# A change to a kernel

A Trainium2 kernel in raw Bass. Each change is traced through the code before it is run; then its result is given, and at the end why.

## The inputs

From the reference program:

~~~python
kernel_name = 'mk_decoder_postln_d1_seqx_r2_cdb7c6'
~~~

The reference program's inputs, by name, type and shape:

~~~text
x: float32 [4, 1024, 512]
ctx_1024: float32 [4, 1024, 512]
L0_attn_wq: float32 [512, 512]
L0_attn_bq: float32 [512]
L0_attn_wk: float32 [512, 512]
L0_attn_bk: float32 [512]
L0_attn_wv: float32 [512, 512]
L0_attn_bv: float32 [512]
L0_attn_wo: float32 [512, 512]
L0_attn_bo: float32 [512]
L0_attn_pw1: float32 [3, 256, 512]
L0_attn_pb1: float32 [3, 256]
L0_attn_pw2: float32 [3, 16, 256]
L0_attn_pb2: float32 [3, 16]
L0_attn_sw1: float32 [256, 512]
L0_attn_sb1: float32 [256]
L0_attn_sw2: float32 [3, 256]
L0_attn_sb2: float32 [3]
L0_xattn_W_Q: float32 [16, 512, 32]
L0_xattn_W_K: float32 [16, 512, 32]
L0_xattn_W_V: float32 [16, 512, 32]
L0_xattn_g_w: float32 [512, 512]
L0_xattn_g_b: float32 [512]
L0_xattn_out_w: float32 [512, 512]
L0_xattn_out_b: float32 [512]
L0_ffn_clip_x: float32 [1]
L0_ffn_clip_down: float32 [1]
L0_ffn_w_gate: float32 [1408, 512]
L0_ffn_w_up: float32 [1408, 512]
L0_ffn_w_down: float32 [512, 1408]
~~~

## The kernel

This version passes the check below. Parts that the changes do not touch are left out, as marked.

~~~python
from contextlib import ExitStack
import numpy as np
import concourse.bass as bass
from concourse import mybir
F32 = mybir.dt.float32
F16 = mybir.dt.float16
BF16 = mybir.dt.bfloat16
ALU = mybir.AluOpType
ACT = mybir.ActivationFunctionType
AXX = mybir.AxisListType.X
P = 128
B, L, D, H, HD = 4, 1024, 512, 16, 32
NT = L // P
I = 1408
IT = I // P
XS = 16.0
WS = 1024.0
US = 1.0 / (XS * WS)
# ... lines 19 to 21 left out
LNP = float(np.log(64.0))
MAGIC = 12582912.0
QMAX = 127.0
SWAP = [i ^ 1 for i in range(32)]
class Queue:
    def __init__(self, sem):
        self.sem, self.n, self.items, self.seen = sem, 0, [], {}
    def wait(self, *tokens):
        need = {}
        for t in tokens:
            if t is not None:
                need[id(t[0])] = max(need.get(id(t[0]), (0, None))[0], t[1]), t[0]
        for k, (v, s) in need.items():
            if self.seen.get(k, 0) < v:
                self.seen[k] = v
                self.items.append(("wait", s, v))
    def run(self, fn, *tokens, inc=True):
        self.wait(*tokens)
        self.items.append(("do", fn, inc))
        if inc:
            self.n += 1
        return (self.sem, self.n)
    def dma(self, dsem, fn, *tokens):
        self.wait(*tokens)
        dsem.n += 16
        self.items.append(("dma", fn, dsem.sem))
        return (dsem.sem, dsem.n)
    def emit(self, eng):
        for it in self.items:
            if it[0] == "wait":
                eng.wait_ge(it[1], it[2])
            elif it[0] == "do":
                ins = it[1](eng)
                if it[2]:
                    ins.then_inc(self.sem, 1)
            else:
                it[1](eng).then_inc(it[2], 16)
class DSem:
    def __init__(self, sem):
        self.sem, self.n = sem, 0
    @property
    def last(self):
# ... lines 64 to 75 stand in the diff
        self.ctx = ExitStack()
        self.pe, self.act, self.dve, self.pool, self.sp = (
            Queue(self.sem(n)) for n in ("pe", "act", "dve", "pool", "sp"))
        self.ndma = 0
    def sem(self, n):
        return self.ctx.enter_context(self.nc.semaphore(f"{self.name}_{n}"))
    def dsem(self):
        self.ndma += 1
        return DSem(self.sem(f"d{self.ndma}"))
    def sb(self, n, shape, dt):
        return self.ctx.enter_context(self.nc.sbuf_tensor(f"{self.name}_{n}", shape, dt))
    def banks(self, n, k, dt=F32):
        return [self.ctx.enter_context(
            self.nc.psum_tensor(f"{self.name}_{n}{i}", [P, 512 if dt == F32 else 1024], dt)) for i in range(k)]
    def close(self, *last):
        self.sp.wait(*last)
        with self.nc.Block() as block:
            block.sync(self.sp.emit)
            block.scalar(self.act.emit)
            block.vector(self.dve.emit)
            block.gpsimd(self.pool.emit)
            block.tensor(self.pe.emit)
        self.ctx.close()
def spread(main, extra):
    done = 0
    for i, step in enumerate(main):
        step()
        upto = (i + 1) * len(extra) // len(main)
        while done < upto:
            extra[done]()
            done += 1
    for step in extra[done:]:
        step()
def timed(main, extra):
    extra = sorted(extra, key=lambda v: v[0])
    for i, step in enumerate(main):
        step()
        while extra and extra[0][0] <= i + 1:
            extra.pop(0)[1]()
    for _, step in extra:
        step()
def steps_of(gen, n):
    return [lambda: next(gen, None)] * n
def split_weight(ph, src, hi, lo, ready, scale):
    th = ph.act.run(lambda e: e.activation(hi, src, ACT.Copy, scale=scale), *ready)
    tl = ph.dve.run(lambda e: e.scalar_tensor_tensor(lo, src, scale, hi, ALU.mult, ALU.subtract), th)
    return th, tl
def norm_stats(ph, y, st, ag, col, ready):
    t = ph.dve.run(lambda e: e.bn_stats(st[:, col, :], y), *ready)
    return ph.dve.run(lambda e: e.bn_aggr(ag[:, col, :], st[:, col, :]), t)
def norm_scale(ph, ag, sd, rs, n, ready):
    t = ph.act.run(lambda e: e.activation(sd[:, 0:n], ag[:, 0:n, 1], ACT.Sqrt, bias=ph.eps[:, 0:1]), *ready)
    return ph.dve.run(lambda e: e.reciprocal(rs[:, 0:n], sd[:, 0:n]), t)
def load(ph, dst, src, *tokens):
    d = ph.dsem()
    return ph.sp.dma(d, lambda e: e.dma_start(dst, src), *tokens)
def set_eps(ph):
    ph.eps = ph.sb("eps", [P, 1], F32)
    ph.eps_t = ph.pool.run(lambda e: e.memset(ph.eps[:, :], EPS))
def attention_phase(nc, A, x1d):
    ph = Phase(nc, "a")
    pe, act, dve, pool, sp = ph.pe, ph.act, ph.dve, ph.pool, ph.sp
    sb = ph.sb
    set_eps(ph)
    stage = Ring([sb(f"stage{i}", [P, L], F32) for i in range(2)])
    xh, xl = sb("xh", [P, 4, L], F16), sb("xl", [P, 4, L], F16)
    Wh = {n: sb(f"{n}h", [P, 4, D], F16) for n in ("wq", "wk", "wv", "wo")}
    Wl = {n: sb(f"{n}l", [P, 4, D], F16) for n in ("wq", "wk", "wv", "wo")}
# ... lines 144 to 147 left out
    b2 = sb("b2", [1, 51], F32)
    bqk = sb("bqk", [P, 8], F32)
    bv, bo = sb("bv", [P, D], F32), sb("bo", [P, D], F32)
    jmask = sb("jmask", [P, 16], F32)
    identb = sb("identb", [P, P], BF16)
# ... lines 153 to 157 left out
    tmp = Ring([sb(f"tmp{i}", [P, 512], F32) for i in range(2)])
# ... lines 159 to 161 left out
    Vl = [sb(f"Vl{i}", [P, NT, D], F16) for i in range(2)]
    Pf = Ring([sb(f"P{i}", [P, 512], F32) for i in range(4)])
    Pr = Ring([(sb(f"Ph{i}", [P, 512], F16), sb(f"Pl{i}", [P, 512], F16)) for i in range(6)])
    Oh, Ol = sb("Oh", [P, 4, L], F16), sb("Ol", [P, 4, L], F16)
    osb = Ring([sb(f"osb{i}", [P, 4, P], F32) for i in range(2)])
# ... lines 167 to 170 left out
    xt = Ring([sb(f"xt{i}", [P, D], F32) for i in range(4)])
    st, ag = sb("st", [P, 4, 6], F32), sb("ag", [P, 4, 2], F32)
    sd, rs = sb("sd", [P, 4], F32), sb("rs", [P, 4], F32)
# ... lines 174 to 179 left out
    gsel, gsc = sb("gsel", [P, 16], F32), sb("gsc", [P, 4], F32)
    qsc, qbi = [sb(f"qsc{i}", [P, 4], F32) for i in range(2)], [sb(f"qbi{i}", [P, 4], F32) for i in range(2)]
    ST, MX, PJ = Ring(ph.banks("st", 3)), Ring(ph.banks("mx", 2)), Ring(ph.banks("pj", 1))
    OB = Ring(ph.banks("o", 2))
    xd = A["xT"]
    d_x = [ph.dsem() for _ in range(2)]
    wst = [Vhf[1][:, 0:4096].bitcast(F32).rearrange("p (a b) -> p a b", b=D),
           Vl[1][:, :, :].rearrange("p a b -> p (a b)").bitcast(F32).rearrange("p (a b) -> p a b", b=D)]
    t_w, t_x, small = {}, {}, []
    d_x = [ph.dsem() for _ in range(2)]
    def load_x(b, k, *tokens):
        i, x, free = stage.next()
        t_x[(b, k)] = (i, x, sp.dma(d_x[i], lambda e: e.dma_start(x[:, :], xd[b, k * P:(k + 1) * P, :]), *free, *tokens))
    def load_w(n, i, *tokens):
        return load(ph, wst[i], A[n].rearrange("(k p) o -> p k o", p=P), *tokens)
    def split_w(n, i, ld):
        t_w[n] = split_weight(ph, wst[i], Wh[n][:, :, :], Wl[n][:, :, :], [ld], WS)
    w1st = [t[:, :, :].rearrange("p a b -> p (a b)").bitcast(F32).rearrange("p (a b) -> p a b", b=L) for t in (Oh, Ol)]
    ld = load_w("wk", 0)
# ... lines 199 to 201 left out
    ld = load_w("wq", 1)
    t_w1 = [load(ph, w1st[i][:, :, c0:c1], A[n].rearrange("(k p) c -> p k c", p=P)[:, 2 * i:2 * i + 2, :])
            for i in range(2) for n, c0, c1 in (("sw1T", 0, 256), ("pw1T", 256, L))]
    for dst, src in ((sw2[:, :, :], A["sw2T"].rearrange("(k p) c -> p k c", p=P)),
                     (pw2[:, :, :], A["pw2T"].rearrange("(k p) c -> p k c", p=P)),
                     (b1[:, :], A["b1"]), (b2[:, :], A["b2"]), (bqk[:, :], A["bqk"]),
                     (bv[:, :], A["bv"].partition_broadcast(P)), (bo[:, :], A["bo"].partition_broadcast(P)),
                     (jmask[:, :], A["c_jmask"]), (identf[:, :], A["c_ident"]), (ones[:, :], A["c_ones"])):
# ... lines 210 to 212 left out
    tm = [load(ph, cm[i][:, 0:P], A[n]) for i, n in enumerate(("c_ident", "c_mqk", "c_mkq"))]
# ... lines 214 to 216 left out
    def split_x(b, k):
        def go():
            i, x, tx = t_x[(b, k)]
            th = act.run(lambda e: e.activation(xh[:, k, :], x[:, :], ACT.Copy, scale=XS), tx, *state["xfree"])
            tr = dve.run(lambda e: e.tensor_reduce(xm[:, k:k + 1], x[:, :], AXX, ALU.add), tx,
                         *state["xmT"].get(b - 1, []))
            tl = dve.run(lambda e: e.scalar_tensor_tensor(
                xl[:, k, :], x[:, :], XS, xh[:, k, :], ALU.mult, ALU.subtract), th)
            stage.release(i, tl)
            state["split"].setdefault(b, []).append(tl)
            state["xm"] = tr
# ... lines 228 to 256 left out
    def policy(b):
# ... lines 258 to 261 left out
        i, pb, free = MX.next()
# ... lines 263 to 269 left out
        p3 = pb[:, 0:16].rearrange("p (c n) -> p c n", n=2)
# ... lines 271 to 278 left out
        i, pb2, free = MX.next()
# ... lines 280 to 314 left out
        i, pb3, free = MX.next()
# ... lines 316 to 337 left out
        i, pb, free = PJ.next()
        tm = yield from mm3(pb[:, :], xh, xl, Wh["wv"], Wl["wv"],
                            [*free, *state["split"][b], *t_w["wv"]],
                            lambda u, v, k: (u[:, k, t * P:(t + 1) * P], v[:, k, :]))
# ... lines 342 to 354 left out
    d_stack = [[[ph.dsem() for _ in range(4)] for _ in range(2)] for _ in range(2)]
# ... lines 356 to 359 left out
        hi, lo = parts[n]
        i, pb, free = PJ.next()
        tm = yield from mm3(pb[:, :], Wh[w], Wl[w], xh, xl, [*free, *state["split"][b], *t_w[w]],
                            lambda p, q, k: (p[:, k, g * P:(g + 1) * P], q[:, k, hf * 512:(hf + 1) * 512]))
        ti, tb, tfree = tmp.next()
# ... lines 365 to 368 left out
        cs = slice(hf * 512, (hf + 1) * 512)
        th = act.run(lambda e: e.activation(hi[:, cs], pb[:, :], ACT.Identity, bias=bi, scale=sc), tm, *dep,
                     *state["qkfree"][n])
        t = act.run(lambda e: e.activation(tb[:, :], pb[:, :], ACT.Identity, bias=bi, scale=sc), *tfree)
        PJ.release(i, t)
        tl = pool.run(lambda e: e.tensor_tensor(lo[:, cs], tb[:, :], hi[:, cs], ALU.subtract), t,
                      *state["qkfree"][n])
# ... lines 376 to 380 left out
        for n, all_, rows in (("k", Ks, "hhl"), ("q", Qs, "hlh")):
# ... lines 382 to 402 left out
            def go():
                i, pb, free = MX.next()
                n = min(512, (qt + 1) * P - hf * 512)
                diag = qt // 4 == hf
                t = pe.run(lambda e: e.matmul(pb[:, 0:n], Qs[s][0:96, j, qt * P:(qt + 1) * P],
                                              Ks[s][0:96, j, hf * 512:hf * 512 + n], start=True, stop=not diag),
                           *free, state["stack"][(u, "k", j)], state["stack"][(u, "q", j)], inc=not diag)
                if diag:
                    t = pe.run(lambda e: e.matmul(pb[:, n - P:n], identb[:, :], mqk[:, :], start=False, stop=True),
                               *tc)
                col = (j * 8 + qt) * 2 + hf
                t = dve.run(lambda e: e.tensor_reduce(nm[:, col:col + 1], pb[:, 0:n], AXX, ALU.max), t,
                            *state["nfree"])
                MX.release(i, t)
                marks.append(t)
            return go
        def finish():
            t = dve.run(lambda e: e.tensor_reduce(
                nm2[:, :], nm[:, :].rearrange("p (a c) -> p a c", c=2), AXX, ALU.max), marks[-1], *state["nfree"])
            i, pb, free = MX.next()
            tm = pe.run(lambda e: e.transpose(pb[0:32, 0:P], nm2[:, :], identf[:, :]), t, *free, *small)
            ta = act.run(lambda e: e.activation(nmT[:, :], pb[0:32, 0:P], ACT.Copy, scale=-1.0, bias=LNP), tm,
                         *([state["neg"][u - 1]] if u else []))
            MX.release(i, ta)
            state["nfree"] = [tm]
            state["neg"][u] = sp.dma(d_neg, lambda e: e.dma_start(Qs[s][96:97, :, :], nmT[:, :]), ta)
# ... lines 429 to 434 left out
    d_neg = ph.dsem()
    held, fresh = [], []
# ... lines 437 to 441 left out
        box = {}
# ... lines 443 to 511 left out
        def step(n):
            def go():
                tick()
                first(*todo[n])
                if len(fresh) > LO:
                    fresh.pop(0)()
                if len(held) > PV:
                    held.pop(0)()
            return go
        return [step(n) for n in range(len(todo))]
    xres = A["x"]
    d_xt = [ph.dsem() for _ in range(4)]
    d_out = [ph.dsem() for _ in range(4)]
    def wo_half(b, qb):
        tiles = []
# ... lines 527 to 552 left out
    def qk(n, order="kq"):
# ... lines 554 to 560 left out
    def at(first, step, fns):
        return [(first + step * i, f) for i, f in enumerate(fns)]
# ... lines 563 to 594 left out
    for _ in range(8):
# ... lines 596 to 599 left out
def retention_phase(nc, A, x1d, x2d, amax):
    ph = Phase(nc, "r")
    pe, act, dve, pool, sp = ph.pe, ph.act, ph.dve, ph.pool, ph.sp
    sb = ph.sb
# ... lines 604 to 610 left out
    qd, kd, gC, blk = (sb(n, [P, 512], F32) for n in ("qd", "kd", "gC", "blk"))
# ... lines 612 to 621 left out
    S = sb("S", [P, NT, D], F32)
# ... lines 623 to 635 left out
    st, ag = sb("st", [P, 4, 6], F32), sb("ag", [P, 4, 2], F32)
    sd, rs = sb("sd", [P, 4], F32), sb("rs", [P, 4], F32)
    PJ, PQ = Ring(ph.banks("pj", 1)), Ring(ph.banks("pq", 1))
    TR = Ring(ph.banks("tr", 1))
# ... lines 640 to 645 left out
        i, w, free = wst.next()
# ... lines 647 to 667 left out
    d_ct = [ph.dsem() for _ in range(2)]
# ... lines 669 to 680 left out
        ci, cs, cfree = cst.next()
# ... lines 682 to 684 left out
    def kv_tile(b, t):
# ... lines 686 to 689 left out
        ci, cs, tl = ctx[(b, t)]
        hi_, (ch, cl), hfree = cth.next()
        th = act.run(lambda e: e.activation(ch[:, :, :], cs[:, :, :], ACT.Copy, scale=XS), tl, *hfree)
# ... lines 693 to 700 left out
        i, pb, free = PJ.next()
        tm = yield from mm3(pb[:, :], ch, cl, Wh["WK"], Wl["WK"], [*free, th, tlo, *t_w["WK"]],
                            lambda u, v, k: (u[:, k, :], v[:, k, :]))
        ai, a, afree = m1.next()
        bi, bb, bfree = m2.next()
        p3 = pb[:, :].rearrange("p (h d) -> p h d", d=HD)
# ... lines 707 to 714 left out
        t2 = dve.run(lambda e: e.tensor_tensor(bp[:, :, :, 1], pp[:, :, :, 0], sn, ALU.mult))
# ... lines 716 to 721 left out
        i, pb2, free = PJ.next()
        tm = yield from mm3(pb2[:, :], ch, cl, Wh["WV"], Wl["WV"], [*free, *t_w["WV"]],
                            lambda u, v, k: (u[:, k, :], v[:, k, :]))
# ... lines 725 to 729 left out
        ri, tr, rfree = TR.next()
# ... lines 731 to 736 left out
        th = act.run(lambda e: e.activation(kTh[:, :, ks], tr3, ACT.Copy), tt, *yfree)
# ... lines 738 to 744 left out
        ri, pb3, free = TR.next()
# ... lines 746 to 751 left out
        dst = S[:, n1, :] if t == 0 else kvm[:, :]
        tq = dve.run(lambda e: e.tensor_tensor(dst, pb3[:, :], blk[:, :], ALU.mult), tm2,
                     *(yfree if t == 0 else state["kvfree"]))
        TR.release(ri, tq)
        if t > 0:
            tq2 = pool.run(lambda e: e.tensor_tensor(S[:, n1, :], S[:, n0, :], gC[:, :], ALU.mult),
                           state["S"][(b, t)], *yfree, *c)
            tq = pool.run(lambda e: e.tensor_tensor(S[:, n1, :], S[:, n1, :], kvm[:, :], ALU.add), tq2, tq)
            state["kvfree"] = [tq]
        state["S"][(b, t + 1)] = tq
    d_xr = [ph.dsem() for _ in range(2)]
    d_yt = [ph.dsem() for _ in range(4)]
    d_out = [ph.dsem() for _ in range(4)]
    def xT_tile(b, hf, k):
        def go():
            r0 = b * L + hf * 512 + k * P
            xi, xr, xfree = xrow.next()
            tl = sp.dma(d_xr[xi], lambda e: e.dma_start(xr[:, :], x1d[r0:r0 + P, :]), *xfree)
            ri, tr, rfree = TR.next()
            for f in range(4):
                tt = pe.run(lambda e, f=f: e.transpose(tr[:, f * P:(f + 1) * P], xr[:, f * P:(f + 1) * P],
                                                       identf[:, :]), tl, *rfree, *c, inc=(f == 3))
            xrow.release(xi, tt)
            tr3 = tr[:, :].rearrange("p (g s) -> p g s", g=4)
            ks = slice(k * P, (k + 1) * P)
            th = act.run(lambda e: e.activation(xTh[:, :, ks], tr3, ACT.Copy, scale=XS), tt, *state["xTfree"])
            tl = dve.run(lambda e: e.scalar_tensor_tensor(xTl[:, :, ks], tr3, XS, xTh[:, :, ks],
                                                          ALU.mult, ALU.subtract), th, *state["xTfree"])
            TR.release(ri, tl)
            state["xT"] = tl
# ... lines 782 to 788 left out
    def group(b, hf, g):
        gs = slice(g * P, (g + 1) * P)
        ts = slice(hf * 512, (hf + 1) * 512)
        box = {}
        def query():
# ... lines 794 to 797 left out
            bi, bb, bfree = q2.next()
            t1 = dve.run(lambda e: e.stream_shuffle(shf[:, :], pb[:, :], SWAP), tm, *state["sfree"])
            t2 = dve.run(lambda e: e.tensor_tensor(a[:, :], pb[:, :], cosQ[:, ts], ALU.mult), *c, *afree)
            PQ.release(i, t2)
            t3 = pool.run(lambda e: e.tensor_tensor(bb[:, :], shf[:, :], sinQ[:, ts], ALU.mult), t1, *c, *bfree)
            state["sfree"] = [t3]
            tq = pool.run(lambda e: e.tensor_tensor(a[:, :], a[:, :], bb[:, :], ALU.add), t3, t2)
# ... lines 805 to 809 left out
            th = act.run(lambda e: e.activation(qh[:, :], a[:, :], ACT.Copy), tq, *state["qhfree"])
            box.update(ai=ai, a=a, th=th, di=di, dq=dq, td=td)
            yield
            tl = dve.run(lambda e: e.tensor_tensor(ql[:, :], a[:, :], qh[:, :], ALU.subtract), th, *state["qhfree"])
# ... lines 814 to 845 left out
        def retain(cc):
# ... lines 847 to 850 left out
            ai, a, ta, _ = box[cc]
            cs = slice(cc * P, (cc + 1) * P)
# ... lines 853 to 865 left out
            if cc == 3:
# ... lines 867 to 869 left out
                late.extend([[0, square], [1, stats], [3, scale], [4, product]])
        def square():
            box["sq"] = act.run(lambda e: e.activation(sq[:, :], box["rb"][:, :], ACT.Square), box["ret"],
                                *state["sqfree"])
        def stats():
            vi, vb, vfree = VB.next()
            for k in range(4):
                cs = slice(k * P, (k + 1) * P)
                tm = pe.run(lambda e, cs=cs: e.matmul(vb[:, cs], sq[:, cs], bones[:, :], start=True, stop=True),
                            box["sq"], *vfree, *c, inc=(k == 3))
            state["sqfree"] = [tm]
            v16 = vb[:, :].rearrange("p (n r) -> p n r", r=32)[:, :, 0]
            t = act.run(lambda e: e.activation(rv[:, 0, :], v16, ACT.Sqrt, bias=ph.eps[:, 0:1]), tm, ph.eps_t,
                        *state["rexfree"])
            VB.release(vi, t)
            t = dve.run(lambda e: e.reciprocal(rv[:, 1, :], rv[:, 0, :]), t)
            box["rex"] = dve.run(lambda e: e.tensor_scalar(
                rex[:, :].rearrange("p (n r) -> p n r", r=32),
                rv[:, 1, :].unsqueeze(2).broadcast_to([P, 16, 32]), XS, None, ALU.mult), t, *state["rexfree"])
        def scale():
            rb = box["rb"]
            vi, vb, vfree = VB.next()
            for k in range(4):
                cs = slice(k * P, (k + 1) * P)
                t = pe.run(lambda e, cs=cs: e.transpose(vb[:, cs], rex[:, cs], identf[:, :]), box["rex"], *vfree,
                           inc=(k == 3))
            state["rexfree"] = [t]
            tg = dve.run(lambda e: e.tensor_tensor(zt[:, :], box["ga"][:, :], vb[:, :], ALU.mult), t, box["gate"],
                         *state["ztfree"])
            VB.release(vi, tg)
            gate.release(box["gi"], tg)
            t = dve.run(lambda e: e.tensor_tensor(zt[:, :], rb[:, :], zt[:, :], ALU.mult), tg)
            RT.release(box["ri"], t)
            box["zt"] = t
        def product():
            th = act.run(lambda e: e.activation(zh[:, g, :], zt[:, :], ACT.Copy), box["zt"], *state["zfree"])
            tz = pool.run(lambda e: e.tensor_tensor(zl[:, g, :], zt[:, :], zh[:, g, :], ALU.subtract), th)
            state["ztfree"] = [tz]
            state["z"].setdefault((b, hf), []).append(tz)
# ... lines 909 to 911 left out
        return steps_of(query(), 4), steps_of(gating(), 3), core
    def out_half(b, hf):
        tiles = []
        def tile(k):
            r0 = b * L + hf * 512 + k * P
            while len(state["z"].get((b, hf), [])) < 4:
                tick()
            yi, y, yfree = yt.next()
            tl = sp.dma(d_yt[yi], lambda e: e.dma_start(y[:, :], x1d[r0:r0 + P, :]), *yfree)
            ty = pool.run(lambda e: e.tensor_tensor(y[:, :], y[:, :], ob[:, :], ALU.add), tl, *c)
            i, pb, free = PJ.next()
            tm = yield from mm3(pb[:, :], zh, zl, Wh["ow"], Wl["ow"], [*free, *state["z"][(b, hf)], *t_w["ow"]],
                                lambda u, v, kk: (u[:, kk, k * P:(k + 1) * P], v[:, kk, :]))
            state["zfree"] = [tm]
            ty = dve.run(lambda e: e.scalar_tensor_tensor(y[:, :], pb[:, :], US, y[:, :], ALU.mult, ALU.add),
                         tm, ty)
            PJ.release(i, ty)
            ts = norm_stats(ph, y[:, :], st, ag, k, [ty])
            tiles.append((yi, y, r0))
            if k == 3:
                tr = norm_scale(ph, ag, sd, rs, 4, [ts, ph.eps_t])
                for kk, (yi2, y2, r2) in enumerate(tiles):
                    tn = dve.run(lambda e, kk=kk, y2=y2: e.tensor_scalar(
                        y2[:, :], y2[:, :], ag[:, kk, 0:1], rs[:, kk:kk + 1], ALU.subtract, ALU.mult), tr)
                    to = sp.dma(d_out[yi2], lambda e, y2=y2, r2=r2: e.dma_start(x2d[r2:r2 + P, :], y2[:, :]), tn)
                    ta = dve.run(lambda e, y2=y2, r2=r2: e.tensor_reduce(
                        amax[:, r2 // P:r2 // P + 1], y2[:, :], AXX, ALU.max, apply_absolute_value=True), tn)
                    yt.release(yi2, to, ta)
        return [f for k in range(4) for f in steps_of(tile(k), 3)]
    def at(first, step, fns):
        return [(first + step * i, f) for i, f in enumerate(fns)]
    def kv(b, hf):
        return [f for t in range(4 * hf, 4 * hf + 4) for f in steps_of(kv_tile(b, t), KV)]
# ... lines 945 to 950 left out
    def made(n, part):
# ... lines 952 to 955 left out
            groups[n] = group(b, hf, n % 4)
        return groups[n][part]
    for f in made(0, 0) + made(0, 1):
        f()
    for h, (b, hf) in enumerate(halves):
        nxt = halves[h + 1] if h + 1 < len(halves) else None
        tiles = kv(*nxt) if nxt else []
        out = out_half(*halves[h - 1]) if h else []
        for g in range(4):
            n = 4 * h + g
            q0, g0 = (3.2, 5.6) if g == 3 else (0.6, 3.6)
            extra = at(q0, 0.8, made(n + 1, 0)[:3]) + at(q0 + 2.6, 0.1, made(n + 1, 0)[3:]) + at(g0, 0.8, made(n + 1, 1))
            mine = tiles[KV * g:KV * g + KV]
            if g == 0:
                extra += at(0.2, 0.48, mine) + at(5.2, 0.48, out[:6])
            elif g == 1:
                extra += at(0.2, 0.48, out[6:]) + at(3.2, 0.48, mine)
            else:
                extra += at(0.4, 0.78, mine)
            if g == 3 and nxt:
                extra += at(0.5, 0.6, [xT_tile(*nxt, k) for k in range(4)])
            main = [(lambda f=f: (tick(), f())) for f in made(n, 2)]
            timed(main, extra)
    for _ in range(8):
        tick()
    for f in out_half(*halves[-1]):
        f()
    ph.close(*[d.last for d in d_out])
def ffn_phase(nc, A, x2d, hd, amax, out):
    ph = Phase(nc, "f")
    pe, act, dve, pool, sp = ph.pe, ph.act, ph.dve, ph.pool, ph.sp
    sb = ph.sb
    set_eps(ph)
    NB, KEEP = B * L // 512, 5
# ... lines 990 to 1005 stand in the diff
    st, ag = sb("st", [P, 4, 6], F32), sb("ag", [P, 4, 2], F32)
# ... lines 1007 to 1055 stand in the diff
    def top(src, k, *ready):
        t = dve.run(lambda e: e.tensor_reduce(scr[:, 10 + k:11 + k], src, AXX, ALU.max), *ready)
        i, pb, free = PJ.next()
        t = pe.run(lambda e: e.transpose(pb[0:1, 0:P], scr[:, 10 + k:11 + k], identf[:, :]), t, *free, *c)
        t = dve.run(lambda e: e.tensor_reduce(one[:, 0:1], pb[0:1, 0:P], AXX, ALU.max), t)
        t = pe.run(lambda e: e.matmul(pb[:, 256:257], ones[0:1, :], one[:, 0:1], start=True, stop=True), t)
        t = dve.run(lambda e: e.scalar_tensor_tensor(
            scr[:, 6 + k:7 + k], scr[:, 4 + k:5 + k], 1.0 / QMAX, pb[:, 256:257], ALU.mult, ALU.mult), t, t_sig)
# ... lines 1064 to 1133 stand in the diff
                    *(x for f in sg.free for x in f))
    for n in range(4):
        t2 = pe.run(lambda e, n=n: e.matmul(pb[:, n * P:(n + 1) * P], ones[:, :], dg[:, n * P:(n + 1) * P],
# ... lines 1137 to 1185 stand in the diff
def build(nc, A, out):
    x1d = nc.dram_tensor("x1_scratch", [B * L, D], F32, kind="Internal").ap()
    x2d = nc.dram_tensor("x2_scratch", [B * L, D], F32, kind="Internal").ap()
    hd = nc.dram_tensor("h_scratch", [3, P, IT, 512], F32, kind="Internal").ap()
    with nc.sbuf_tensor("amax", [P, 32], F32) as amax:
        attention_phase(nc, A, x1d)
        retention_phase(nc, A, x1d, x2d, amax)
        ffn_phase(nc, A, x2d, hd, amax, out)
def constants():
    f = np.float32
    half = HD // 2
    base = (np.arange(0, HD, 2, dtype=f) + f(0.4 * HD)) / f(1.4 * HD)
    power = np.arange(-(L // 2), L - L // 2, dtype=f) / f(512.0)
    scale = base[None, :].astype(np.float64) ** power[:, None].astype(np.float64)
    inv = f(1.0) / (f(10000.0) ** (np.arange(half, dtype=f) / f(half)))
    ang = (np.arange(L, dtype=f)[:, None] * inv[None, :]).astype(np.float64)
    sin, cos = np.sin(ang), np.cos(ang)
    gam = (f(1.0) - np.exp(np.linspace(np.log(1.0 / 32.0), np.log(1.0 / 512.0), H).astype(f))).astype(np.float64)
    up = US * QS
    cq = np.repeat(cos * scale, 2, axis=1).T * up
    sq = np.repeat(sin * scale, 2, axis=1).T * up
    sq[0::2] *= -1
    n = np.arange(P)
    dist = n[None, :] - n[:, None]
    dm = np.where(dist[:, None, :] >= 0, gam[None, :, None] ** np.maximum(dist, 0)[:, None, :], 0.0)
    hp = np.arange(P) // HD
    g = np.arange(4)
    hh = 4 * g[None, :] + hp[:, None]
    blk = (hp[:, None] == hp[None, :]).astype(np.float64)
    neg = -1e30
    return {
        "c_ident": np.eye(P), "c_ones": np.ones((P, P)),
        "c_mqk": np.where(n[None, :] > n[:, None], neg, 0.0),
        "c_mkq": np.where(n[None, :] < n[:, None], neg, 0.0),
        "c_jmask": (np.arange(16)[None, :] % 4 == hp[:, None]),
        "c_cosQ": np.tile(cq, (4, 1)), "c_sinQ": np.tile(sq, (4, 1)),
        "c_cosK": np.repeat(cos / scale, 2, axis=1) * up, "c_sinK": sin / scale * up,
# ... lines 1223 to 1226 left out
        "c_blk": np.tile(blk, (1, 4)), "c_bones": blk / HD,
    }
def kernel(**inputs):
    import concourse.bacc as bacc
    from concourse.bass_utils import run_bass_kernel_spmd
# ... lines 1232 to 1235 left out
    heads = lambda w: c(w.transpose(1, 0, 2).reshape(D, D))
    arrays = {
        "x": c(v["x"].reshape(B * L, D)), "xT": c(v["x"].transpose(0, 2, 1)),
        "ctxT": c(v["ctx_1024"].transpose(0, 2, 1)),
        "wq": c(a("wq").T), "wk": c(a("wk").T), "wv": c(a("wv").T), "wo": c(a("wo").T),
        "sw1T": c(a("sw1").T), "pw1T": c(a("pw1").transpose(2, 0, 1).reshape(D, 768)),
        "sw2T": c(a("sw2").T), "pw2T": c(a("pw2").transpose(0, 2, 1).reshape(768, H)),
        "b1": c(np.concatenate([a("sb1").reshape(2, P), a("pb1").reshape(6, P)]).T),
        "b2": c(np.concatenate([a("sb2"), a("pb2").reshape(48)])[None, :]),
# ... lines 1245 to 1249 left out
        "w_gate": c(v["L0_ffn_w_gate"]), "w_up": c(v["L0_ffn_w_up"]), "w_down": c(v["L0_ffn_w_down"]),
# ... lines 1251 to 1253 left out
    A = {}
    feed = {}
    for n, t in arrays.items():
        feed[f"in_{n}"] = t
        A[n] = nc.dram_tensor(f"in_{n}", t.shape, mybir.dt.from_np(t.dtype), kind="ExternalInput").ap()
    out = nc.dram_tensor("out_0", (B * L, D), F32, kind="ExternalOutput").ap()
    build(nc, A, out)
    res = run_bass_kernel_spmd(nc, [feed], core_ids=[0])
    return np.asarray(res.results[0]["out_0"]).reshape(B, L, D)
~~~

## The check

Each version is built for the chip and then run in the instruction-level simulator with its race detector on. The run must end, and the outputs must be finite and agree with the reference within bounds. A version can fail by a data race, a semaphore race, a deadlock, NaN or inf, wrong values, a read of memory that it has not written, or a refusal by the build. The simulator fills memory that was never written with NaN and refuses most reads of bytes that still belong to an earlier tile.

## Change 1, to the kernel above

~~~diff
--- before.py
+++ after.py
@@ -64,12 +64,16 @@
         return (self.sem, self.n)
 class Ring:
     def __init__(self, bufs):
-        self.bufs, self.i, self.free = bufs, -1, [[] for _ in bufs]
+        self.bufs, self.i, self.free, self.held = bufs, -1, [[] for _ in bufs], set()
     def next(self):
-        self.i = (self.i + 1) % len(self.bufs)
+        n = len(self.bufs)
+        assert len(self.held) < n
+        self.i = next(j % n for j in range(self.i + 1, self.i + 1 + n) if j % n not in self.held)
+        self.held.add(self.i)
         return self.i, self.bufs[self.i], self.free[self.i]
     def release(self, i, *tokens):
         self.free[i] = list(tokens)
+        self.held.discard(i)
 class Phase:
     def __init__(self, nc, name):
         self.nc, self.name = nc, name
@@ -990,16 +994,16 @@
     wg, wu = sb("wg", [P, 4, I], BF16), sb("wu", [P, 4, I], BF16)
     wd = sb("wd", [P, IT, D], BF16)
     hs = [sb(f"h{i}", [P, IT, 512], F32) for i in range(KEEP)]
-    hq = sb("hq", [P, IT, 512], BF16)
-    sg = Ring([sb(f"sg{i}", [P, 512], F32) for i in range(2)])
+    hqr = Ring([sb(f"hq{i}", [P, IT, 512], BF16) for i in range(2)])
+    sg = Ring([sb(f"sg{i}", [P, 512], F32) for i in range(3)])
     identb, identf, ones = sb("identb", [P, P], BF16), sb("identf", [P, P], F32), sb("ones", [P, P], F32)
-    xr = Ring([sb(f"xr{i}", [P, D], F32) for i in range(4)])
-    xq = Ring([sb(f"xq{i}", [P, D], BF16) for i in range(2)])
+    xr = Ring([sb(f"xr{i}", [P, D], F32) for i in range(8)])
+    xq = Ring([sb(f"xq{i}", [P, D], BF16) for i in range(3)])
     xqT = Ring([sb(f"xqT{i}", [P, 4, 512], BF16) for i in range(2)])
     wm, ws, wr = sb("wm", [P, 32], F32), sb("ws", [P, 32], F32), sb("wr", [P, 32], F32)
     hm = sb("hm", [P, NB * IT], F32)
     one = sb("one", [1, P], F32)
-    cv = sb("cv", [P, 2], F32)
+    cv, magic = sb("cv", [P, 2], F32), sb("magic", [P, 1], F32)
     scr = sb("scr", [P, 16], F32)
     sdr = sb("sdr", [P, D], F32)
     gsc, usc = sb("gsc", [P, IT], F32), sb("usc", [P, IT], F32)
@@ -1007,49 +1011,85 @@
     sd, rs = sb("sd", [P, 4], F32), sb("rs", [P, 4], F32)
     PJ = Ring(ph.banks("pj", 6))
     TRb = Ring([b[:, 0:512] for b in ph.banks("tr", 2, BF16)])
+    def at(first, step, fns):
+        return [(first + step * i, f) for i, f in enumerate(fns)]
+    d_xr = [ph.dsem() for _ in range(8)]
+    rows = {}
+    def load_x(blk, k):
+        r0 = blk * 512 + k * P
+        ri, r, rfree = xr.next()
+        rows[(blk, k)] = ri, r, r0, sp.dma(d_xr[ri], lambda e: e.dma_start(r[:, :], x2d[r0:r0 + P, :]), *rfree)
     c = [load(ph, identf[:, :], A["c_ident"]), load(ph, ones[:, :], A["c_ones"]),
          load(ph, cv[:, 0:1], A["clip_x"].partition_broadcast(P)),
          load(ph, cv[:, 1:2], A["clip_down"].partition_broadcast(P))]
+    for k in range(4):
+        load_x(0, k)
+    stg = {"w_gate": hs[0], "w_up": hs[1],
+           "w_down": flat(hs[2])[:, 0:4 * I].rearrange("p (t c) -> p t c", c=I)}
+    ldw = {}
+    for it in range(IT):
+        for n in ("w_gate", "w_up"):
+            ldw[(n, it)] = load(ph, stg[n][:, it, :], A[n][it * P:(it + 1) * P, :])
+    for n in range(4):
+        ldw[("w_down", n)] = load(ph, stg["w_down"][:, n, :], A["w_down"][n * P:(n + 1) * P, :])
     ti = dve.run(lambda e: e.tensor_copy(identb[:, :], identf[:, :]), c[0])
-    def quant(src, tmpbuf, dst, r, ready, wfree=()):
-        t = dve.run(lambda e: e.tensor_scalar(tmpbuf, src, r, QMAX, ALU.mult, ALU.min), *ready)
-        t = dve.run(lambda e: e.tensor_scalar(tmpbuf, tmpbuf, -QMAX - 1.0, MAGIC, ALU.max, ALU.add), t)
-        return act.run(lambda e: e.activation(dst, tmpbuf, ACT.Copy, bias=-MAGIC), t, *wfree)
-    def weight(name, buf, buf2, rows, cols, dst, col0, dstT):
-        src = A[name].rearrange("(t p) c -> p t c", p=P)
-        nt, nc_ = rows // P, cols // P
-        stg = flat(buf)[:, 0:nt * cols].rearrange("p (t c) -> p t c", c=cols)
-        q = buf2[:, 0:nt * cols].rearrange("p (t c) -> p t c", c=cols)
-        ld = load(ph, stg, src)
-        cs = slice(col0, col0 + nt)
-        t = dve.run(lambda e: e.tensor_reduce(wm[:, cs], stg, AXX, ALU.max, apply_absolute_value=True), ld)
-        t = dve.run(lambda e: e.tensor_scalar(ws[:, cs], wm[:, cs], 1.0 / QMAX, None, ALU.mult), t)
-        t = dve.run(lambda e: e.reciprocal(wr[:, cs], ws[:, cs]), t)
-        toks = []
-        for n in range(nt):
-            tq = quant(stg[:, n, :], stg[:, n, :], q[:, n, :], wr[:, col0 + n:col0 + n + 1], [t])
-            for k0 in range(0, nc_, 4):
-                kn = min(4, nc_ - k0)
-                i, pb, free = TRb.next()
-                for k in range(kn):
-                    tt = pe.run(lambda e, n=n, k=k, k0=k0, pb=pb: e.transpose(
-                        pb[:, k * P:(k + 1) * P], q[:, n, (k0 + k) * P:(k0 + k + 1) * P], identb[:, :]),
-                        tq, ti, *free, inc=(k == kn - 1))
-                eng = dve if (n + k0) % 2 else act
-                src3 = pb[:, 0:kn * P].rearrange("p (k o) -> p k o", o=P)
-                d3 = dst[:, k0:k0 + kn, n * P:(n + 1) * P]
-                if (n + k0 // 4) % 2:
-                    tt = dve.run(lambda e, a=d3, s=src3: e.tensor_copy(a, s), tt)
-                else:
-                    tt = act.run(lambda e, a=d3, s=src3: e.activation(a, s, ACT.Copy), tt)
-                TRb.release(i, tt)
-                toks.append(tt)
-        return toks
-    hqs = [hq, sb("hq2", [P, IT, 512], BF16)]
-    t_g = weight("w_gate", hs[0], flat(hqs[0]), I, D, wg, 0, True)
-    t_u = weight("w_up", hs[1], flat(hqs[1]), I, D, wu, IT, True)
-    t_d = weight("w_down", hs[2], flat(hs[3]).bitcast(BF16), D, I, wd, 2 * IT, True)
-    wait_w = {0: t_g, 1: t_u, 2: t_d, 3: t_d}
+    tmg = dve.run(lambda e: e.memset(magic[:, :], MAGIC))
+    def quant(src, dst, r, ready):
+        t = act.run(lambda e: e.activation(src, src, ACT.Identity, bias=magic[:, 0:1], scale=r), *ready, tmg)
+        yield
+        t = dve.run(lambda e: e.tensor_scalar(src, src, MAGIC - QMAX - 1.0, MAGIC + QMAX, ALU.max, ALU.min), t)
+        yield
+        d, wfree = dst()
+        return act.run(lambda e: e.activation(d, src, ACT.Copy, bias=-MAGIC), t, *wfree)
+    flip = [0]
+    def turned(src, n, r, dst, ready, wfree=()):
+        box = []
+        def target():
+            box[:] = xq.next()
+            return box[1][:, 0:n * P], box[2]
+        tq = yield from quant(src, target, r, ready)
+        qi, q = box[0], box[1]
+        yield
+        i, pb, free = TRb.next()
+        for f in range(n):
+            tt = pe.run(lambda e, f=f: e.transpose(pb[:, f * P:(f + 1) * P], q[:, f * P:(f + 1) * P], identb[:, :]),
+                        tq, ti, *free, inc=(f == n - 1))
+        xq.release(qi, tt)
+        yield
+        p3 = pb[:, 0:n * P].rearrange("p (f t) -> p f t", f=n)
+        flip[0] ^= 1
+        if flip[0]:
+            t = act.run(lambda e: e.activation(dst, p3, ACT.Copy), tt, *wfree)
+        else:
+            t = dve.run(lambda e: e.tensor_copy(dst, p3), tt, *wfree)
+        TRb.release(i, t)
+        return tq, t
+    def row_scale(src, col, ready):
+        t = dve.run(lambda e: e.tensor_reduce(wm[:, col:col + 1], src, AXX, ALU.max, apply_absolute_value=True), ready)
+        t = dve.run(lambda e: e.tensor_scalar(ws[:, col:col + 1], wm[:, col:col + 1], 1.0 / QMAX, None, ALU.mult), t)
+        return dve.run(lambda e: e.reciprocal(wr[:, col:col + 1], ws[:, col:col + 1]), t)
+    wready = {}
+    def weight(it, n, w, c0):
+        src = stg[n][:, it, :]
+        t = row_scale(src, c0 + it, ldw[(n, it)])
+        yield
+        tq, t2 = yield from turned(src, 4, wr[:, c0 + it:c0 + it + 1], w[:, :, it * P:(it + 1) * P], [t])
+        wready.setdefault(it, []).append(t2)
+        stgfree[n].append(tq)
+    stgfree = {"w_gate": [], "w_up": [], "w_down": []}
+    dready = []
+    def weight_down(n, c0):
+        src = stg["w_down"][:, n, :]
+        cn = min(4, IT - c0)
+        if c0 == 0:
+            box["down"] = row_scale(src, 2 * IT + n, ldw[("w_down", n)])
+        t = box["down"]
+        yield
+        tq, t2 = yield from turned(src[:, c0 * P:(c0 + cn) * P], cn, wr[:, 2 * IT + n:2 * IT + n + 1],
+                                   wd[:, c0:c0 + cn, n * P:(n + 1) * P], [t])
+        dready.append(t2)
+        stgfree["w_down"].append(tq)
+    box = {}
     t = act.run(lambda e: e.activation(scr[:, 0:2], cv[:, :], ACT.Exp, scale=-1.0), *c)
     t = dve.run(lambda e: e.tensor_scalar(scr[:, 2:4], scr[:, 0:2], 1.0, None, ALU.add), t)
     t_sig = dve.run(lambda e: e.reciprocal(scr[:, 4:6], scr[:, 2:4]), t)
@@ -1064,70 +1104,106 @@
         PJ.release(i, t)
         return dve.run(lambda e: e.reciprocal(scr[:, 8 + k:9 + k], scr[:, 6 + k:7 + k]), t)
     t_sx = top(amax[:, :], 0)
-    t = dve.run(lambda e: e.tensor_scalar(gsc[:, :], ws[:, 0:IT], scr[:, 6:7], None, ALU.mult), t_sx)
-    t_sc = dve.run(lambda e: e.tensor_scalar(usc[:, :], ws[:, IT:2 * IT], scr[:, 6:7], None, ALU.mult), t)
-    d_xr = [ph.dsem() for _ in range(4)]
-    d_h = ph.dsem()
-    hring = Ring([hs[KEEP - 1], hs[KEEP - 2]])
-    place = {}
-    hready = {}
-    order = list(range(NB))
-    spill = order[:NB - KEEP]
+    xts = {}
+    def prep_x(blk, k):
+        if (blk, k) not in rows:
+            load_x(blk, k)
+        yield
+        if k == 0:
+            xts[blk] = [*xqT.next(), []]
+        ri, r, _, tl = rows.pop((blk, k))
+        _, xT, xfree, toks = xts[blk]
+        tq, t = yield from turned(r[:, :], 4, scr[:, 8:9], xT[:, :, k * P:(k + 1) * P], [tl, t_sx], xfree)
+        xr.release(ri, tq)
+        toks.append(t)
     d_sp = [ph.dsem() for _ in range(2)]
-    spilled = {}
-    for n, blk in enumerate(order):
-        xi, xT, xfree = xqT.next()
-        for k in range(4):
-            r0 = blk * 512 + k * P
-            ri, r, rfree = xr.next()
-            tl = sp.dma(d_xr[ri], lambda e, r=r, r0=r0: e.dma_start(r[:, :], x2d[r0:r0 + P, :]), *rfree)
-            qi, q, qfree = xq.next()
-            tq = quant(r[:, :], r[:, :], q[:, :], scr[:, 8:9], [tl, t_sx], qfree)
-            xr.release(ri, tq)
-            i, pb, free = TRb.next()
-            for f in range(4):
-                tt = pe.run(lambda e, f=f, q=q, pb=pb: e.transpose(
-                    pb[:, f * P:(f + 1) * P], q[:, f * P:(f + 1) * P], identb[:, :]), tq, *free, inc=(f == 3))
-            xq.release(qi, tt)
-            tx = act.run(lambda e, pb=pb, xT=xT, k=k: e.activation(
-                xT[:, :, k * P:(k + 1) * P], pb[:, 0:512].rearrange("p (f t) -> p f t", f=4), ACT.Copy), tt, *xfree)
-            TRb.release(i, tx)
-        if blk in spill:
-            bi = (n % 2) + KEEP - 2
-        else:
-            bi = n - len(spill)
+    spill = list(range(NB - KEEP))
+    spilled, place, tmax = {}, {}, []
+    def block(blk):
+        bi = KEEP - 2 + blk % 2 if blk in spill else blk - len(spill)
         hbuf = hs[bi]
-        prev = [spilled[m] for m in spilled if place[m] == bi] + list(wait_w.get(bi, []))
+        prev = [spilled[m] for m in spilled if place[m] == bi]
+        prev += [stgfree[n][-1] for i, n in enumerate(("w_gate", "w_up", "w_down")) if i == bi]
         place[blk] = bi
-        hts = []
-        for it in range(IT):
+        xi, xT, _, tx = xts[blk]
+        held = []
+        def products(it):
+            assert len(wready[it]) > 1
             i, pg, free = PJ.next()
             i2, pu, free2 = PJ.next()
-            for dst, w, fr, tw, ii in ((pg, wg, free, t_g, 0), (pu, wu, free2, t_u, 1)):
+            for dst, w, fr, ii in ((pg, wg, free, 0), (pu, wu, free2, 1)):
                 for k in range(4):
-                    tm = pe.run(lambda e, dst=dst, w=w, k=k, it=it, xT=xT: e.matmul(
+                    tm = pe.run(lambda e, dst=dst, w=w, k=k: e.matmul(
                         dst[:, :], w[:, k, it * P:(it + 1) * P], xT[:, k, :], start=(k == 0), stop=(k == 3)),
-                        tx, *fr, *tw, inc=(k == 3))
+                        *tx, *fr, *wready[it], inc=(k == 3))
                 if ii == 0:
                     tg = tm
+            if it == IT - 1:
+                xqT.release(xi, tm)
+            held.append((it, i, pg, i2, pu, tg, tm))
+        def gated():
+            it, i, pg, i2, pu, tg, tm = held.pop(0)
             si, s, sfree = sg.next()
-            ta = act.run(lambda e, s=s, pg=pg, it=it: e.activation(
-                s[:, :], pg[:, :], ACT.Silu, scale=gsc[:, it:it + 1]), tg, t_sc, *sfree)
+            if blk == 0:
+                t = dve.run(lambda e: e.tensor_tensor(gsc[:, it:it + 1], ws[:, it:it + 1], scr[:, 6:7], ALU.mult), t_sx)
+                tsc = dve.run(lambda e: e.tensor_tensor(
+                    usc[:, it:it + 1], ws[:, IT + it:IT + it + 1], scr[:, 6:7], ALU.mult), t)
+                wready[it].append(tsc)
+            tsc = wready[it][-1]
+            ta = act.run(lambda e: e.activation(s[:, :], pg[:, :], ACT.Silu, scale=gsc[:, it:it + 1]), tg, tsc, *sfree)
             PJ.release(i, ta)
-            th = dve.run(lambda e, s=s, pu=pu, it=it, hbuf=hbuf: e.scalar_tensor_tensor(
+            th = dve.run(lambda e: e.scalar_tensor_tensor(
                 hbuf[:, it, :], pu[:, :], usc[:, it:it + 1], s[:, :], ALU.mult, ALU.mult), tm, ta, *prev)
             PJ.release(i2, th)
             sg.release(si, th)
-            tmx = dve.run(lambda e, it=it, blk=blk, hbuf=hbuf: e.tensor_reduce(
+            made.append((it, th))
+            if len(made) > 1:
+                peak()
+        def peak():
+            it, th = made.pop(0)
+            tmx = dve.run(lambda e: e.tensor_reduce(
                 hm[:, blk * IT + it:blk * IT + it + 1], hbuf[:, it, :], AXX, ALU.max, apply_absolute_value=True), th)
-        xqT.release(xi, tm)
-        hready[blk] = th
-        if blk in spill:
-            spilled[blk] = sp.dma(d_sp[n % 2], lambda e, blk=blk, hbuf=hbuf: e.dma_start(hd[blk], hbuf[:, :, :]), th, tmx)
-    t_sh = top(hm[:, :], 1, tmx)
+            tmax[:] = [tmx]
+            if it == IT - 1 and blk in spill:
+                spilled[blk] = sp.dma(d_sp[blk % 2], lambda e: e.dma_start(hd[blk], hbuf[:, :, :]), th, tmx)
+        made = []
+        def step(it):
+            def go():
+                products(it)
+                if len(held) > LAG:
+                    gated()
+            return go
+        return [step(it) for it in range(IT)], [gated] * LAG + [peak]
+    def staged(first, gap, step, gens, n):
+        return [v for i, g in enumerate(gens) for v in at(first + step * i, gap, steps_of(g, n))]
+    LAG = 2
+    for f in [v[1] for v in sorted(staged(0, 1, 1, [weight(0, "w_gate", wg, 0), weight(0, "w_up", wu, IT)]
+                                          + [prep_x(0, k) for k in range(4)]
+                                          + [weight(1, "w_gate", wg, 0), weight(1, "w_up", wu, IT)], 6),
+                                   key=lambda v: v[0])]:
+        f()
+    after = []
+    for blk in range(NB):
+        extra = at(0.9, 1, after)
+        if blk + 1 < NB:
+            extra += at(-1, 0, [lambda k=k, blk=blk: load_x(blk + 1, k) for k in range(4)])
+            extra += staged(4.0 if blk else 5.0, 0.78, 0.8, [prep_x(blk + 1, k) for k in range(4)], 6)
+        if blk == 0:
+            extra += staged(-1.0, 0.4, 0.5, [weight(it, *v) for it in range(2, IT)
+                                              for v in (("w_gate", wg, 0), ("w_up", wu, IT))], 6)
+        if 1 <= blk <= 2:
+            extra += staged(0.3, 0.9, 1.6, [weight_down(n, c0) for n in (2 * blk - 2, 2 * blk - 1)
+                                            for c0 in range(0, IT, 4)], 6)
+        if blk == NB - 1:
+            extra += [(2, lambda: [load_x(len(spill), k) for k in range(4)])]
+        main, after = block(blk)
+        timed(main, extra)
+    for f in after:
+        f()
+    t_sh = top(hm[:, :], 1, *tmax)
     i, pb, free = PJ.next()
     dg = sg.bufs[0]
-    t = tmx
+    t = None
     for n in range(4):
         t = dve.run(lambda e, n=n: e.tensor_scalar(dg[:, n * P:(n + 1) * P], identf[:, :],
                                                    ws[:, 2 * IT + n:2 * IT + n + 1], None, ALU.mult), t, *c,
@@ -1137,49 +1213,74 @@
                                             start=True, stop=True), t, *free, inc=(n == 3))
     t_sd = dve.run(lambda e: e.tensor_scalar(sdr[:, :], pb[:, :], scr[:, 7:8], None, ALU.mult), t2, t_sh)
     PJ.release(i, t_sd)
-    second = [b for b in order if b not in spill] + spill
-    hqr = Ring(hqs)
-    hqr.release(0, *t_g)
-    hqr.release(1, *t_u)
-    d_back = [ph.dsem() for _ in range(len(spill))]
-    d_out = [ph.dsem() for _ in range(4)]
-    back = {}
-    kept = [b for b in order if b not in spill]
-    for n, blk in enumerate(second):
-        hbuf = hs[place[blk]] if blk in kept else hs[kept.index(kept[second.index(blk) - KEEP])]
+    sg.release(0, t2)
+    kept = list(range(len(spill), NB))
+    second = kept + spill
+    d_back = [ph.dsem() for _ in spill]
+    d_out = [ph.dsem() for _ in range(8)]
+    back, hqt = {}, {}
+    def requant(n):
+        if n >= NB:
+            return []
+        blk = second[n]
+        hbuf = hs[place[blk]] if blk in kept else hs[place[kept[n - KEEP]]]
         ready = [t_sh] if blk in kept else [t_sh, back[blk]]
         qi, q, qfree = hqr.next()
-        for lo in range(0, IT, 4):
-            tq = quant(hbuf[:, lo:lo + 4, :] if lo + 4 <= IT else hbuf[:, lo:IT, :],
-                       hbuf[:, lo:min(lo + 4, IT), :], q[:, lo:min(lo + 4, IT), :], scr[:, 9:10], ready, qfree)
-        if n < len(spill):
-            blk2 = spill[n]
-            back[blk2] = sp.dma(d_back[n], lambda e, blk2=blk2, hbuf=hbuf: e.dma_start(hbuf[:, :, :], hd[blk2]),
-                                tq, spilled[blk2])
-        tiles = []
-        for k in range(4):
-            r0 = blk * 512 + k * P
-            ri, y, rfree = xr.next()
-            tl = sp.dma(d_xr[ri], lambda e, y=y, r0=r0: e.dma_start(y[:, :], x2d[r0:r0 + P, :]), *rfree)
+        toks = {}
+        hqt[n] = qi, q, toks
+        def part(lo, hi):
+            toks[lo] = yield from quant(hbuf[:, lo:hi, :], lambda: (q[:, lo:hi, :], qfree), scr[:, 9:10], ready)
+            if hi == IT and n < len(spill):
+                b2 = spill[n]
+                back[b2] = sp.dma(d_back[n], lambda e: e.dma_start(hbuf[:, :, :], hd[b2]), *toks.values(), spilled[b2])
+        return [part(lo, min(lo + 2, IT)) for lo in range(0, IT, 2)]
+    def down(n):
+        blk = second[n]
+        qi, q, toks = hqt[n]
+        held, tiles = [], []
+        def product(k):
             i, pb, free = PJ.next()
             for it in range(IT):
-                tm = pe.run(lambda e, it=it, k=k, q=q, pb=pb: e.matmul(
+                tm = pe.run(lambda e, it=it: e.matmul(
                     pb[:, :], q[:, it, k * P:(k + 1) * P], wd[:, it, :], start=(it == 0), stop=(it == IT - 1)),
-                    tq, *free, *t_d, inc=(it == IT - 1))
+                    toks[it - it % 2], *free, *dready, inc=(it == IT - 1))
+            if k == 3:
+                hqr.release(qi, tm)
+            held.append((k, i, pb, tm))
+        def residual():
+            k, i, pb, tm = held.pop(0)
+            ri, y, r0, tl = rows.pop((blk, k))
             si, s, sfree = sg.next()
-            t = dve.run(lambda e, s=s, pb=pb: e.tensor_tensor(s[:, :], pb[:, :], sdr[:, :], ALU.mult), tm, t_sd, *sfree)
+            t = dve.run(lambda e: e.tensor_tensor(s[:, :], pb[:, :], sdr[:, :], ALU.mult), tm, t_sd, *sfree)
             PJ.release(i, t)
-            ty = pool.run(lambda e, y=y, s=s: e.tensor_tensor(y[:, :], y[:, :], s[:, :], ALU.add), t, tl)
+            ty = pool.run(lambda e: e.tensor_tensor(y[:, :], y[:, :], s[:, :], ALU.add), t, tl)
             sg.release(si, ty)
-            ts = norm_stats(ph, y[:, :], st, ag, k, [ty])
-            tiles.append((ri, y, r0))
-        hqr.release(qi, tm)
-        tr = norm_scale(ph, ag, sd, rs, 4, [ts, ph.eps_t])
-        for k, (ri, y, r0) in enumerate(tiles):
-            tn = dve.run(lambda e, k=k, y=y: e.tensor_scalar(
-                y[:, :], y[:, :], ag[:, k, 0:1], rs[:, k:k + 1], ALU.subtract, ALU.mult), tr)
-            to = sp.dma(d_out[ri], lambda e, y=y, r0=r0: e.dma_start(out[r0:r0 + P, :], y[:, :]), tn)
-            xr.release(ri, to)
+            tiles.append((ri, y, r0, ty))
+        def stats(k):
+            tiles[k] += (norm_stats(ph, tiles[k][1][:, :], st, ag, k, [tiles[k][3]]),)
+        def finish():
+            tr = norm_scale(ph, ag, sd, rs, 4, [tiles[3][4], ph.eps_t])
+            for k, (ri, y, r0, _, _) in enumerate(tiles):
+                tn = dve.run(lambda e, k=k, y=y: e.tensor_scalar(
+                    y[:, :], y[:, :], ag[:, k, 0:1], rs[:, k:k + 1], ALU.subtract, ALU.mult), tr)
+                to = sp.dma(d_out[ri], lambda e, y=y, r0=r0: e.dma_start(out[r0:r0 + P, :], y[:, :]), tn)
+                xr.release(ri, to)
+            if n + 2 < NB:
+                for k in range(4):
+                    load_x(second[n + 2], k)
+        return [lambda: product(0), lambda: product(1), residual, lambda: product(2), residual, lambda: stats(0),
+                lambda: product(3), residual, lambda: stats(1)], [lambda: stats(2), residual, lambda: stats(3), finish]
+    for f in [v[1] for v in sorted(staged(0, 1, 1, requant(0), 3), key=lambda v: v[0])]:
+        f()
+    for k in range(4):
+        load_x(second[1], k)
+    tail = []
+    for n in range(NB):
+        main, after = down(n)
+        timed(main, at(0.5, 1.5, tail) + staged(0.6, 0.8, 1.2, requant(n + 1), 3))
+        tail = after
+    for f in tail:
+        f()
     ph.close(*[d.last for d in d_out])
 def flat(h):
     return h[:, :, :].rearrange("p a b -> p (a b)")
~~~

### Trace

1. Hunks in order.
   - `Ring` gains `held`: `next` skips held slots and asserts one is free; `release` discards. This touches all three phases.
   - FFN buffers: `hqr` holds two `hq`, `sg` 3, `xr` 8, `xq` 3, plus `magic`.
   - The prologue becomes `load_x`, per-row weight DMAs into `hs[0..2]`, and the generators `quant`, `turned`, `weight`, `weight_down`.
   - First pass: `prep_x`, `block`, `gated`, `peak`, scheduled by `timed`.
   - `sg.release(0, t2)` follows the `dg` products.
   - Second pass: `requant` and `down` with lagged `residual`, `stats`, `finish`.

2. Space, FFN, bytes per partition: `hs` 5×22528 = 112640; `hq` 22528; `wg`, `wu` 22528; `wd` 11264; `sg` 6144; `xr` 16384; `xq` 3072; `xqT` 8192; identities and ones 1280; `sdr` 2048; `one` 512; `wm/ws/wr` 384; `hm` 352; the rest about 460 with `amax`. The sum is about 207.8 thousand. The Trainium skill's SBUF page gives about 208 KiB usable, 212992. It fits. PSUM is 6+2 banks.

3. Does `held` break the older phases? In retention `PJ` has one bank. A second `next` before a release would now assert; earlier it would have handed out a bank with stale free tokens. `xT_tile`, `stats`, `scale` and `out_half` all release what they take, and `yt` has its four released at k=3. Release lines for `q2`, `m2` and several attention rings are left out, so nothing is found against them.

4. Late closures: lambdas run at `close`. In `turned`, `load_x`, `products`, `gated`, `peak` and `part`, captured names are locals of one call or bound defaults. At phase scope `pb` is captured by the `dg` products and by `t_sd`; no later statement there rebinds it. Closed.

5. `quant`: ScalarE computes `src*r + MAGIC` in place, rounding to an integer at spacing 1. VectorE clamps to MAGIC-128..MAGIC+127, and ScalarE subtracts MAGIC. The result is the same integer as before. `magic` is memset with token `tmg`, which the first activation waits on. Each later stage waits the previous token. Operands are fp32 in SBUF with [P,1] scalars, legal on both engines.

6. Yield counts: `weight`, `weight_down` and `prep_x` have 1+2+2 yields, so six `next` calls finish them. `part` has two yields, so three suffice.

7. Are the weights ready? In block 0 the `w_up` generator for `it` starts at -1+0.5(2·it-3) and ends 2.0 later, at `it`-0.5. For it=2 that is 1.5, run after main index 1; for it=10 it is 9.5, run after index 9. The assert `len(wready[it]) > 1` therefore holds. it=0 and 1 finish in the prologue.

8. `TRb` (2) and `xq` (3): `xq` is held from step 3 to 4, `TRb` from 4 to 5. Weight generators hold 0.4 every 0.5, `prep_x` 0.78 every 0.8, `weight_down` 0.9 every 1.6. Each family holds at most one and only two families coincide. In the prologue at equal times the lower generator comes first, so release precedes take. No assertion.

9. `PJ` with LAG=2: before `products(2)` four banks are held, then six, then `gated` frees two. At a block border the old block holds four; step 0 makes six, the extra at 0.9 returns two, step 1 makes six, 1.9 returns two, and step 2 makes six before its own `gated`. It never exceeds six.

10. `gsc` reads `ws[:, it]` while waiting only for `t_sx`, an older VectorE token. Does a same-engine read see a stale statistic? The Trainium skill's VectorE page says the DRAIN does not make such a read safe, and names a semaphore as one cure. In `row_scale` the reciprocal waits for the `ws` token on the same queue, for gate and up alike, ahead of `gated`. That wait covers the read.

11. Staging reuse: block indices are 3,4,3,0,1,2,3,4. Blocks 3, 4, 5 write `hs[0..2]` waiting `stgfree[n][-1]`, the last ScalarE copy, appended in order; all weight generators are flushed by the end of blocks 0 and 2. Block 2 waits `spilled[0]`, set by block 0's final `peak` during block 1. Block 6 waits 32 on `d_sp[0]`, and block 7 waits `spilled[1]`. Each spill waits `th` and `tmx`.

12. `xr`: block 0 holds four and releases them; each block then loads four. Block 7 loads rows of block 3, then `second[1]` makes eight. `finish` releases four before loading `second[n+2]`. Each load waits the slot's tokens, so `d_xr[ri]` increments follow their earlier consumers. `xqT` alternates slots, released by the last up-projection and waited through `xfree`.

13. `dg` writes wait all `sg.free` tokens; `t2` guards its reuse. `ws[:, 2*IT+n]` precedes those tokens. `top(hm, 1, *tmax)` follows the final `peak`, after all of `after` has run.

14. Second pass: parts 0,2,..,10 give `toks` keys matching `it - it % 2`. The n=0 part ending at 11 finishes last and issues `back[0]` after all `toks` and `spilled[0]`. `requant(5)` maps to `kept[0]`, slot 0, and waits `back[0]`. `hqr` slot 0 is released by `product(3)` of n=0 before `requant(2)`.

15. `ag` reuse: old `finish` sits at 5.0, run after main index 4, while new `stats(0)` is index 5. `bn_aggr` waits on `bn_stats`, a later count than `tn`, so the old `ag` reads are complete; ScalarE's read completes before `tr`. `stats(2)` at 0.5 finds three tiles, and `finish` finds five-element tuples.

16. Deadlock: every token waited on belongs to an already traced operation, and queues are emitted in trace order, so the trace order is a valid serial execution.

17. Forecast: no fault in the printed code. The riskiest new access is the `ws` read in `gated`, closed by `row_scale`'s reciprocal wait; next comes `ag` under the lagged `finish`, closed by the aggregation's own wait. Remaining doubt lies in unprinted ring releases under the new assertion.

Verdict before the run: it passes the check (chance of passing: 85 in 100).

### Result

The version passed the check.

## Why change 1 passed

A near version read memory that it had not written, or went out of bounds:

~~~text
RuntimeError: Attempt to read data for sbuf tensor f_wu (id: 170) accessed memory that's potentially conflicting with
  - r_WQh (line 86, 
~~~

From that version to this one:

~~~diff
--- before.py
+++ after.py
@@ -65,10 +65,14 @@
 class Ring:
     def __init__(self, bufs):
-        self.bufs, self.i, self.free = bufs, -1, [[] for _ in bufs]
+        self.bufs, self.i, self.free, self.held = bufs, -1, [[] for _ in bufs], set()
     def next(self):
-        self.i = (self.i + 1) % len(self.bufs)
+        n = len(self.bufs)
+        assert len(self.held) < n
+        self.i = next(j % n for j in range(self.i + 1, self.i + 1 + n) if j % n not in self.held)
+        self.held.add(self.i)
         return self.i, self.bufs[self.i], self.free[self.i]
     def release(self, i, *tokens):
         self.free[i] = list(tokens)
+        self.held.discard(i)
 class Phase:
     def __init__(self, nc, name):
@@ -1125,4 +1129,5 @@
         held = []
         def products(it):
+            assert len(wready[it]) > 1
             i, pg, free = PJ.next()
             i2, pu, free2 = PJ.next()
@@ -1180,9 +1185,10 @@
     after = []
     for blk in range(NB):
-        extra = at(1.1, 1, after)
+        extra = at(0.9, 1, after)
         if blk + 1 < NB:
-            extra += staged(4.0 if blk else 5.0, 0.9, 0.8, [prep_x(blk + 1, k) for k in range(4)], 6)
+            extra += at(-1, 0, [lambda k=k, blk=blk: load_x(blk + 1, k) for k in range(4)])
+            extra += staged(4.0 if blk else 5.0, 0.78, 0.8, [prep_x(blk + 1, k) for k in range(4)], 6)
         if blk == 0:
-            extra += staged(-0.6, 0.45, 0.5, [weight(it, *v) for it in range(2, IT)
+            extra += staged(-1.0, 0.4, 0.5, [weight(it, *v) for it in range(2, IT)
                                               for v in (("w_gate", wg, 0), ("w_up", wu, IT))], 6)
         if 1 <= blk <= 2:
~~~

The easiest place to break is tracing order. `products(it)` takes its weight waits from `*wready[it]` when it is traced, so a token appended later gives no wait.

In `weight`, `wready.setdefault(it, []).append(t2)` runs on the sixth `next`, five gaps after the start. The up generator for `it` has index 2·it-3. In the near version it ended at -0.6 + 0.5(2·it-3) + 2.25 = it+0.15. `timed` runs an extra only once its time is at most i+1, so this one ran after `products(it)` was traced. For it=2 that is 2.15, while only extras up to 2 precede `products(2)`. The gate generator ended at it-0.35, in time. The matmul therefore read `wu` before its copy, which fits the message: `f_wu` conflicting with the earlier phase's `r_WQh`. The failing trip is likely `it`=2, the first one that is late; the message as printed names no instruction.

Now `staged(-1.0, 0.4, 0.5, ...)` ends the up generator at it-0.5, and `assert len(wready[it]) > 1` would stop the build otherwise. The deciding rule comes from the code: a wait holds only for tokens that exist at tracing.

The move from 1.1 to 0.9 also matters. At 1.1 the old block's first `gated` came after step 1 had taken two more `PJ` banks with six outstanding. No run shows that fault alone.

On a chip. No chip run of this version is shown, and a pass in the simulator leaves that open.

The trace in hindsight. The forecast was right. Step 7 decided it: the up weight ends at it-0.5, so it=2 finishes at 1.5 after main index 1, and it=10 at 9.5 after index 9. Steps 8 and 9 close the two other schedule risks; the recount gives at most six `PJ` banks, and 0.78 stays under the 0.8 stagger.

Step 5's "the same integer as before" is too strong, though. The old code rounded `src*r` to fp32 on VectorE before it added `MAGIC`, while the Trainium skill's ScalarE page gives scale and bias as one fused multiply-add with a single rounding, so a product very close to a half can round to the neighbouring integer. The check allows bounds, and the version passed.

Step 3 left open the attention and retention rings whose release lines are left out. The pass settles that the new assertion does not fire there. Step 2's space total recounts to 207784 bytes, and the build accepted it.

To carry over. When a raw Bass kernel interleaves generators by time values and collects wait tokens in lists, compute when each producer's last step is traced against the consumer that reads the list, for the first and last trips of both operands.
